# Gated cross-attention followed by a routed top-two mixture-of-experts layer

A Trainium2 kernel in raw Bass, and a series of changes to it. Each change is traced through the code, then its result is given.

The kernel takes 32 sequences in eight groups of four and walks 13 × 4 steps, written (g, k) below; each engine's `step` handles the sequence or group that its lag selects. TensorE forms projections, scores and transposes in PSUM, ScalarE copies and exponentiates, VectorE reduces, normalises and routes, and GPSIMD builds masked operands and issues indirect DMAs. Each group's normalised rows go into one of two boxes of `xr`, with destinations in `posi`, and eight sends scatter them into `rows`; a later loop runs the experts over slots of 128 rows. Each engine executes its own instruction list, and semaphores such as `s_q`, `s_v`, `s_pos`, `s_xr` and `s_send` order buffers that pass between engines.

## The inputs

The reference program's inputs, by name, type and shape:

~~~text
x: float32 [32, 128, 128]
ctx_2048: float32 [32, 128, 256]
mask_BxS2_fk1: float32 [32, 128]
g_xattn: float32 [1]
g_ffn: float32 [1]
L0_xattn_W_src: float32 [256, 256]
L0_xattn_b_src: float32 [256]
L0_xattn_W_tgt: float32 [128, 128]
L0_xattn_b_tgt: float32 [128]
L0_xattn_W_out: float32 [128, 256]
L0_xattn_b_out: float32 [128]
L0_ffn_router_w: float32 [8, 128]
L0_ffn_w1: float32 [8, 128, 512]
L0_ffn_w2: float32 [8, 512, 128]
~~~

## The kernel

This version passes the check below. Parts that the changes do not touch are left out, as marked.

~~~python
from contextlib import ExitStack
import concourse.bass as bass
from concourse import mybir
F32 = mybir.dt.float32
BF16 = mybir.dt.bfloat16
U32 = mybir.dt.uint32
I32 = mybir.dt.int32
F32R = mybir.dt.float32r
ALU = mybir.AluOpType
ACT = mybir.ActivationFunctionType
AX = mybir.AxisListType
BATCH = 32
T = 128
D = 128
SRC = 256
FCH = SRC // 128
HEADS = 8
HD = D // HEADS
HALF = HEADS // 2
VPAD = 32
EXPERTS = 8
HID = 512
HCH = HID // 128
GROUP = 4
GROUPS = BATCH // GROUP
EPS = 1e-5
SCALE = float(HD) ** -0.5
MASKED = 1e30
LAG_PROJ = 4
LAG_SCORE = 5
LAG_ST = 6
LAG_PV = 7
LAG_O = 8
LAG_OUT = 3
LAG_ROUTE = 4
LAG_SEND = 5
DRAINED = GROUPS + LAG_SEND
ROW = D + 2
CAP = BATCH * T
REGION = CAP + 128
PICKS = 2 * BATCH * T
RING = 8
XRING = 4
LAG_UP = 1
LAG_DOWN = 2
SLOTS = PICKS // 128 + EXPERTS - 1
SPARE = SLOTS - PICKS // 128
NOWHERE = 1 << 20
SENDS = (range(0), range(0, 3), range(3, 6), range(6, 8))
KQ = 4
def each_step(eng, body):
    for g in range(DRAINED):
        for k in range(GROUP):
            body(g, k)
def sequence(g, k, lag):
    n = GROUP * g + (k - lag)
    if isinstance(n, int) and not 0 <= n < BATCH:
        return None
    return n
def group(g, lag):
    n = g - lag
    if isinstance(n, int) and not 0 <= n < GROUPS:
        return None
    return n
def outbox(G):
    return G % 2, G // 2
def each_slot(eng, body):
    for r in range(RING):
        body(0, r)
    with eng.Fori(1, SLOTS // RING) as q:
        for r in range(RING):
            body(q, r)
    for n in range(SLOTS // RING * RING, SLOTS + LAG_DOWN):
        body(n // RING, n % RING)
def slot_of(q, r, lag):
    j = RING * q + (r - lag)
    if isinstance(j, int) and not 0 <= j < SLOTS:
        return None
    return j
def wait(eng, sem, value):
    if not isinstance(value, int) or value > 0:
        eng.wait_ge(sem, value)
def gated_cross_attention_moe(nc, x, ctxT, mask, weights, vectors, w1, w2, ident_c, tables_c,
                              integers_c, rows, picked, out):
    with ExitStack() as stack:
        def sb(name, shape, dt=F32):
            return stack.enter_context(nc.sbuf_tensor(name, shape, dt))
        def bank(name, cols=512):
            return stack.enter_context(nc.psum_tensor(name, [128, cols], F32))
        def sem(name):
            return stack.enter_context(nc.semaphore(name))
# ... lines 92 to 116 left out
        wout_g = sb("wout_g", [128, 2, D])
        bout_g = sb("bout_g", [128, D])
        tgates = sb("tgates", [128, 2])
        w1s = sb("w1s", [128, EXPERTS, HID])
        w2s = sb("w2s", [128, EXPERTS, HCH, D])
        maskbc = sb("maskbc", [128, BATCH * T])
        maskn = sb("maskn", [BATCH, T])
        pen = sb("pen", [128, BATCH * T], BF16)
        pencol = sb("pencol", [128, BATCH])
        headcol = sb("headcol", [128, HALF])
        kbias = sb("kbias", [128, HALF])
        negident = sb("negident", [128, 128], F32R)
        scratch = sb("scratch", [128, 32])
        pscratch = sb("pscratch", [128, 32])
        ascratch = sb("ascratch", [128, 2])
        minus_half = sb("minus_half", [128, GROUP])
        xs = sb("xs", [128, BATCH, D])
        ctxs = sb("ctxs", [128, GROUP, FCH, T])
        xn = sb("xn", [128, GROUP, D])
        xnT = sb("xnT", [128, 2, T])
        kT = sb("kT", [128, KQ, T])
        qT = sb("qT", [128, KQ, T])
        kblk = sb("kblk", [128, KQ, HALF, T])
        qblk = sb("qblk", [128, KQ, HALF, T])
        vals = sb("vals", [128, 4, HEADS, VPAD])
        probT = sb("probT", [128, 2, HEADS, T])
        rowmax = sb("rowmax", [128, KQ, HEADS], F32R)
        oT = sb("oT", [128, 2, T])
        rsum = sb("rsum", [128, 2, HEADS])
        on = sb("on", [128, GROUP, D])
        onT = sb("onT", [128, GROUP, T])
        st1 = sb("st1", [128, GROUP, 6])
        mv1 = sb("mv1", [128, GROUP, 2])
# ... lines 150 to 234 left out
        s_nm1 = sem("s_nm1")
        s_ln1 = sem("s_ln1")
        s_rs1 = sem("s_rs1")
        s_mr1 = sem("s_mr1")
        s_xn = sem("s_xn")
        s_xb = sem("s_xb")
        s_xT = sem("s_xT")
        s_xnT = sem("s_xnT")
        s_proj = sem("s_proj")
        s_kbias = sem("s_kbias")
        s_q = sem("s_q")
        s_v = sem("s_v")
        s_xo = sem("s_xo")
        s_kblk = sem("s_kblk")
        s_qblk = sem("s_qblk")
        s_sc = sem("s_sc")
        s_max = sem("s_max")
        s_st = sem("s_st")
        s_exp = sem("s_exp")
        s_pv = sem("s_pv")
        s_oT = sem("s_oT")
        s_o = sem("s_o")
        s_rsum = sem("s_rsum")
        s_on = sem("s_on")
# ... lines 259 to 293 left out
        ROUTE = 23
        SELECTED = 18
        STATS = 2 * GROUP
        POS = 5
        SEND = 16 * 2 * GROUP
        PLAN = 16
        PAD_ROWS = 3
        x_v = x.rearrange("b t d -> t b d")
        out_v = out.rearrange("b t d -> t b d")
        picked_v = picked.rearrange("(b t k) d -> t b k d", t=T, k=2)
        mask_v = mask.rearrange("b t -> (b t)").unsqueeze(0)
        M0 = 2 * GROUP * T
        ROWS = (slice(0, 64), slice(64, 128))
        def flat(ap):
            return ap.rearrange("p a b -> p (a b)")
        def heads(ap):
            return ap.rearrange("p (h s) -> p h s", h=HALF)
        def seqs(ap):
            return ap.rearrange("p (b s) -> p b s", b=GROUP)
        def experts_of(engine, first, count):
            at = (slot_exp[0:1, first:first + count] if isinstance(first, int)
                  else slot_exp[0:1, bass.ds(first, count)])
            _, values = nc.values_load_multi_w_load_instructions(
                at, engines=[engine], min_val=0, max_val=EXPERTS - 1,
                skip_runtime_bounds_check_because="the plan takes the minimum with the last expert")
            return [bass.ds(v, 1) for v in values]
        block = stack.enter_context(nc.Block())
        @block.sync
        def _(sp):
            def row_of(at, highest):
                return nc.values_load(
                    at, engines=[mybir.EngineType.SP], min_val=0, max_val=highest,
                    skip_runtime_bounds_check_because="no expert has more than CAP rows, and no "
                    "slot past an expert's last one starts behind SPARE slots of zeros")
            sp.dma_start(xs[:, 0:GROUP, :], x_v[:, 0:GROUP, :]).then_inc(s_x, 16)
            sp.dma_start(ident[:, :], ident_c).then_inc(s_ident, 16)
            sp.dma_start(wts[:, :], weights).then_inc(s_wts, 16)
            sp.dma_start(vecs[:, :], vectors.broadcast_to([128, D + 2])).then_inc(s_wts, 16)
            for b in range(2):
                sp.dma_start(ctxs[:, b, :, :], ctxT[:, b, :, :]).then_inc(s_ctx[b], 16)
            sp.dma_start(maskbc[:, 0:M0], mask_v[:, 0:M0].broadcast_to([128, M0])).then_inc(s_mask0, 16)
            sp.dma_start(tables[:, :], tables_c).then_inc(s_tables, 16)
            sp.dma_start(maskn[:, :], mask).then_inc(s_tables, 16)
# ... lines 337 to 340 left out
            sp.dma_start(integers[:, :], integers_c).then_inc(s_ints, 16)
            def loads(g, more=True, experts=False):
                if more:
                    sp.wait_ge(s_x, 16 * (g + 1))
                    sp.dma_start(xs[:, bass.ds(GROUP * (g + 1), GROUP), :],
                                 x_v[:, bass.ds(GROUP * (g + 1), GROUP), :]).then_inc(s_x, 16)
                    wait(sp, s_mask, 16 * (g - 1))
                    sp.dma_start(maskbc[:, bass.ds(GROUP * T * (g + 1), GROUP * T)],
                                 mask_v[:, bass.ds(GROUP * T * (g + 1), GROUP * T)]
                                 .broadcast_to([128, GROUP * T])).then_inc(s_mask, 16)
                for b in range(GROUP):
                    sp.wait_ge(s_proj, GROUP * g + (b - GROUP + 1))
# ... lines 353 to 381 left out
            for r in range(RING):
                sp.dma_start(xg[:, r, :], rows[bass.ds(first[r], 128), :]).then_inc(f_load[r], 16)
            def load(j, r):
                at = row_of(slot_row[0:1, j:j + 1] if isinstance(j, int)
                            else slot_row[0:1, bass.ds(j, 1)], (EXPERTS + 1) * REGION - 128)
                sp.wait_ge(f_send[r], 2 * (j - r))
                sp.dma_start(xg[:, r, :], rows[bass.ds(at, 128), :]).then_inc(f_load[r], 16)
            with sp.Fori(1, SLOTS // RING) as q:
                for r in range(RING):
# ... lines 391 to 395 left out
            for G in range(GROUPS):
                sp.dma_start(yb[G], picked_v[:, GROUP * G:GROUP * (G + 1), :, :]).then_inc(s_yb[G], 16)
            sp.wait_ge(s_out, 16 * GROUPS)
        @block.gpsimd
        def _(pool):
            nc.gpsimd.memset(minus_half[:, :], -0.5).then_inc(s_zero, 1)
            nc.gpsimd.memset(vals[:, :, :, :], 0.0).then_inc(s_zero, 1)
            pool.wait_ge(s_zero, 2)
            nc.gpsimd.memset(vals[:, :, :, HD:HD + 1], 1.0).then_inc(s_pool0, 1)
            def step(g, k):
                G = group(g, 0)
                if k == 1 and G is not None:
                    pool.wait_ge(s_ln1, G + 1)
                    wait(pool, s_xn, GROUP * G)
                    nc.gpsimd.tensor_tensor(rs1[:, :], ve1[:, :], minus_half[:, :],
                                            ALU.pow).then_inc(s_rs1, 1)
                    pool.wait_ge(s_rs1, G + 1)
                    pool.wait_ge(s_nm1, G + 1)
                    nc.gpsimd.tensor_tensor(mr1[:, :], nm1[:, :], rs1[:, :], ALU.mult).then_inc(s_mr1, 1)
                G = group(g, LAG_OUT)
                if k == 2 and G is not None:
                    pool.wait_ge(s_ln2, G + 1)
                    wait(pool, s_x2n, GROUP * G)
                    nc.gpsimd.tensor_tensor(rs2[:, :], ve2[:, :], minus_half[:, :],
                                            ALU.pow).then_inc(s_rs2, 1)
                n = sequence(g, k, LAG_PROJ)
                if n is not None:
                    r = (k - LAG_PROJ) % KQ
                    if isinstance(n, int) and n == 0:
                        pool.wait_ge(s_late, 2)
                    pool.wait_ge(s_q, n + 1)
                    wait(pool, s_st, n - 3)
                    nc.gpsimd.tensor_tensor(
                        qblk[:, r, :, :], qT[:, r, :].unsqueeze(1).broadcast_to([128, HALF, T]),
                        headcol[:, :].unsqueeze(2).broadcast_to([128, HALF, T]), ALU.mult).then_inc(s_qblk, 1)
                G = group(g, 1)
                if k == 0 and G is not None:
                    if isinstance(G, int) and G == 0:
                        pool.wait_ge(s_mask0, 16)
                    wait(pool, s_mask, 16 * (G - 1))
                    cols = bass.ds(GROUP * T * G, GROUP * T)
                    nc.gpsimd.tensor_scalar(pen[:, cols], maskbc[:, cols], -1.0, MASKED,
                                            ALU.add, ALU.mult).then_inc(s_pen, 1)
                G = group(g, LAG_SEND)
                if SENDS[k] and G is not None:
                    i = outbox(G)[0]
                    pool.wait_ge(s_pos, POS * G + POS)
                    pool.wait_ge(s_rt, ROUTE * G + ROUTE)
                    pool.wait_ge(s_xr, 2 * G + 2)
                    settled()
                    for t in SENDS[k]:
                        pick, b = divmod(t, GROUP)
                        nc.gpsimd.indirect_dma_start(
                            out=rows, out_offset=bass.IndirectOffsetOnAxis(
                                ap=posi[:, i, pick, b:b + 1], axis=0),
                            in_=xr[:, i, pick, b, :], in_offset=None).then_inc(s_send[i], 16)
                G = group(g, 0)
                if k == 3 and G is not None:
                    if isinstance(g, int) and g == 0:
                        pool.wait_ge(s_setup, 3)
                        pool.wait_ge(s_tables, 32)
                    pool.wait_ge(s_xn, GROUP * G + GROUP)
                    nc.gpsimd.tensor_tensor(
                        xs[:, bass.ds(GROUP * G, GROUP), :], xs[:, bass.ds(GROUP * G, GROUP), :],
                        bout_g[:, :].unsqueeze(1).broadcast_to([128, GROUP, D]),
                        ALU.add).then_inc(s_xb, 1)
            bound = pool.to_reg(PICKS - 1)
            carriers = []
            def settled():
                carriers.append(None)
                c = len(carriers) % 32
                return nc.gpsimd.tensor_tensor(pscratch[0:1, c:c + 1], minus_half[0:1, 0:1],
                                               minus_half[0:1, 0:1], ALU.add)
            each_step(pool, step)
            def send(j, r):
                pool.wait_ge(f_y, j + 1)
                wait(pool, f_settled, j)
                settled().then_inc(f_settled, 1)
                nc.gpsimd.indirect_dma_start(
                    out=picked, out_offset=bass.IndirectOffsetOnAxis(
                        ap=xg[:, r, D + 1:D + 2].bitcast(I32), axis=0),
                    in_=yo[:, r, :], in_offset=None, bounds_check=bound,
                    oob_is_err=False).then_inc(f_send[r], 16)
# ... lines 479 to 486 left out
        def _(act):
            act.wait_ge(s_wts, 32)
            nc.scalar.activation(tgates[:, :], gates, ACT.Tanh).then_inc(s_gate, 1)
            def normalise(G, seqs_of):
                for b in seqs_of:
                    nc.scalar.activation(
                        xn[:, b, :], xs[:, bass.ds(GROUP * G + b, 1), :].rearrange("p o d -> p (o d)"),
                        ACT.Identity, bias=mr1[:, b:b + 1], scale=rs1[:, b:b + 1]).then_inc(s_xn, 1)
            def step(g, k):
                n = sequence(g, k, LAG_PROJ)
                if n is not None:
                    act.wait_ge(s_xT, n + 1)
                    wait(act, s_proj, n - 1)
                    nc.scalar.activation(xnT[:, (k - LAG_PROJ) % 2, :], ps_xT[:, 0:T],
                                         ACT.Copy).then_inc(s_xnT, 1)
                n = sequence(g, k, LAG_ST)
                if n is not None:
                    r = (k - LAG_ST) % 2
                    if isinstance(n, int) and n == 0:
                        act.wait_ge(s_pencol, 1)
                    act.wait_ge(s_st, n + 1)
                    wait(act, s_pv, n - 1)
                    nc.scalar.activation(
                        probT[:, r, :, :].rearrange("p (i a) t -> p i (a t)", a=2),
                        ps_st[:, :].rearrange("p (i c) -> p i c", c=2 * T), ACT.Exp, scale=SCALE,
                        bias=pencol[:, bass.ds(n, 1)]).then_inc(s_exp, 1)
                G = group(g, LAG_OUT)
                if k == 0 and G is not None:
                    act.wait_ge(s_onTp, G + 1)
                    wait(act, s_oproj, G)
                    nc.scalar.activation(flat(onT[:, :, :]), ps_tail[:, :], ACT.Copy).then_inc(s_onT, 1)
                n = sequence(g, k, LAG_PROJ)
                if n is not None:
                    act.wait_ge(s_proj, n + 1)
                    wait(act, s_st, n - 3)
                    nc.scalar.activation(kT[:, (k - LAG_PROJ) % KQ, :], ps_proj[:, 0:T], ACT.Identity,
                                         bias=bkey)
                    if isinstance(n, int) and n == 0:
                        act.wait_ge(s_kbias, 1)
                    for j in range(HALF):
                        last = nc.scalar.activation(
                            kblk[:, (k - LAG_PROJ) % KQ, j, :], ps_proj[:, 0:T], ACT.Identity,
                            scale=headcol[:, j:j + 1], bias=kbias[:, j:j + 1])
                    last.then_inc(s_kblk, 1)
                    wait(act, s_pv, n - 3)
                    nc.scalar.activation(
                        vals[:, (k - LAG_PROJ) % 4, :, 0:HD],
                        ps_proj[:, 2 * T:3 * T].rearrange("p (h c) -> p h c", c=HD),
                        ACT.Copy).then_inc(s_v, 1)
                G = group(g, LAG_ROUTE)
                if k == 0 and G is not None:
                    act.wait_ge(s_x2Tp, G + 1)
                    wait(act, s_lg, G)
                    nc.scalar.activation(flat(x2nT[:, :, :]), ps_tail[:, :],
                                         ACT.Copy).then_inc(s_x2nT, 1)
                n = sequence(g, k, LAG_PV)
                if n is not None:
                    act.wait_ge(s_pv, n + 1)
                    wait(act, s_o, n)
                    nc.scalar.activation(flat(oT[:, :, :]), ps_o[:, 0:2 * T], ACT.Copy).then_inc(s_oT, 1)
                G = group(g, LAG_ROUTE)
                if k == 2 and G is not None:
                    act.wait_ge(s_rt, ROUTE * G + 2)
                    nc.scalar.activation(flat(lexp[:, :, :]), flat(lcen[:, :, :]),
                                         ACT.Exp).then_inc(s_lexp, 1)
                G = group(g, LAG_ROUTE)
                if k == 1 and G is not None:
                    box, used = outbox(G)
                    wait(act, s_send[box], SEND * used)
                    for i in range(2):
                        nc.scalar.activation(xr[:, box, i, :, 0:D], x2n[:, :, :],
                                             ACT.Copy).then_inc(s_xr, 1)
                G = group(g, 0)
                if k == 2 and G is not None:
                    act.wait_ge(s_mr1, G + 1)
                    wait(act, s_xT, GROUP * (G - 1) + 3)
                    normalise(G, range(3))
                if k == 3 and G is not None:
                    wait(act, s_xT, GROUP * G)
                    normalise(G, range(3, GROUP))
            each_step(act, step)
            nc.scalar.activation(ascratch[:, :], tgates[:, :], ACT.Gelu)
            def work(q, r):
                j = slot_of(q, r, 0)
                if j is not None:
                    act.wait_ge(f_xT, j + 1)
                    wait(act, f_up, j - XRING + 1)
                    nc.scalar.activation(xt[:, r % XRING, :], ps_x[r % 2][:, 0:128],
                                         ACT.Copy).then_inc(f_xt, 1)
                j = slot_of(q, r, LAG_UP)
                if j is not None:
                    i = (r - LAG_UP) % 2
                    act.wait_ge(f_up, j + 1)
                    wait(act, f_down, j - 1)
                    nc.scalar.activation(hid[:, i, :, :], heads(ps_score[i][:, :]),
                                         ACT.Gelu).then_inc(f_gelu, 1)
            each_slot(act, work)
            for G in range(GROUPS):
                act.wait_ge(s_y2, G + 1)
                act.dma_start(out_v[:, GROUP * G:GROUP * (G + 1), :],
                              xs[:, GROUP * G:GROUP * (G + 1), :]).then_inc(s_out, 16)
        @block.vector
        def _(dve):
            carriers = []
            def settled():
                carriers.append(None)
                c = len(carriers) % 32
                nc.vector.memset(scratch[:, c:c + 1], 0.0)
            def statistics(G, s, st, mv, ve, nm, done, used):
# ... lines 596 to 604 left out
                dve.wait_ge(s, STATS * G + STATS)
                nc.vector.tensor_scalar(nm[:, :], mv[:, :, 0], -1.0, None, ALU.mult).then_inc(done[0], 1)
                nc.vector.tensor_scalar(ve[:, :], mv[:, :, 1], EPS, None, ALU.add).then_inc(done[1], 1)
            def early_setup():
                dve.wait_ge(s_gate, 1)
                nc.vector.tensor_scalar(flat(wout_g[:, :, :]), wout, tgates[:, 0:1], None,
                                        ALU.mult).then_inc(s_setup, 1)
                nc.vector.tensor_scalar(bout_g[:, :], bout, tgates[:, 0:1], None,
                                        ALU.mult).then_inc(s_setup, 1)
                dve.wait_ge(s_tables, 32)
                dve.wait_ge(s_ident, 16)
                nc.vector.memset(ones_b[:, :], 1.0).then_inc(s_ones, 1)
                nc.vector.tensor_reduce(headcol[:, :], headmask.rearrange("p (i a) -> p a i", a=HALF), AX.X,
                                        ALU.add).then_inc(s_late, 1)
                nc.vector.tensor_scalar(negident[:, :], ident[:, :], -1.0, None, ALU.mult).then_inc(s_late, 1)
                dve.wait_ge(s_late, 1)
                nc.vector.tensor_scalar(kbias[:, :], headcol[:, :], bkey, None, ALU.mult).then_inc(s_kbias, 1)
                dve.wait_ge(s_maskT, 1)
                nc.vector.tensor_scalar(pencol[:, :], ps_tail[:, D:D + BATCH], -1.0, MASKED,
                                        ALU.add, ALU.mult).then_inc(s_pencol, 1)
                dve.wait_ge(s_bias, 1)
                dve.wait_ge(s_setup, 2)
                nc.vector.tensor_tensor(bout_g[:, :], bout_g[:, :], ps_tail[:, 0:D],
                                        ALU.add).then_inc(s_setup, 1)
            def late_setup():
                nc.vector.memset(padrow[:, 0:D], 0.0).then_inc(s_pad0, 1)
                nc.vector.memset(before[:, :], 0.0).then_inc(s_late, 1)
                nc.vector.memset(rsum[:, :, :], 1.0).then_inc(s_late, 1)
                dve.wait_ge(s_tables, 32)
                dve.wait_ge(s_ints, 16)
                nc.vector.tensor_copy(padrow[:, D:ROW].bitcast(I32), padmeta).then_inc(s_pad0, 1)
                nc.vector.tensor_copy(strict_b[:, :], strict).then_inc(s_late, 1)
                nc.vector.tensor_scalar(regions[:, :], iota8, float(REGION), None, ALU.mult).then_inc(s_late, 1)
                dve.wait_ge(s_late, 6)
                settled()
            def routing(G):
                at = [0]
                def then(ins):
                    at[0] += 1
                    ins.then_inc(s_rt, 1)
                def done(count):
                    dve.wait_ge(s_rt, ROUTE * G + count)
                def per_expert(ap):
                    return ap.unsqueeze(2).broadcast_to([128, GROUP, EXPERTS])
                def first():
                    logits = seqs(ps_tail[:, :])[:, :, 0:EXPERTS]
                    dve.wait_ge(s_lg, G + 1)
# ... lines 652 to 686 left out
                def third():
                    done(17)
                    then(nc.vector.reciprocal(tinv[:, :], tsum[:, :]))
                    done(18)
                    then(nc.vector.tensor_reduce(picks[:, :], sel_b[:, :, :].rearrange("p b e -> p e b"),
                                                 AX.X, ALU.add))
                    done(19)
                    then(nc.vector.tensor_scalar(tw[:, :], tinv[:, :], tgates[:, 1:2], None, ALU.mult))
                    done(21)
                    assert at[0] == 21
                return first, second, third
            def label(G):
                box, used = outbox(G)
                wait(dve, s_send[box], SEND * used)
                nc.vector.tensor_copy(
                    xr[:, box, :, :, D + 1].bitcast(I32),
                    dest[:, bass.ds(GROUP * G, GROUP), :].rearrange("p b k -> p k b")).then_inc(s_rt, 1)
                dve.wait_ge(s_rt, ROUTE * G + 21)
                nc.vector.tensor_tensor(
                    xr[:, box, :, :, D].rearrange("p k b -> p b k"), topp[:, :, :],
                    tw[:, :].unsqueeze(2).broadcast_to([128, GROUP, 2]), ALU.mult).then_inc(s_rt, 1)
                dve.wait_ge(s_rt, ROUTE * G + ROUTE)
            def place_picks(G):
                dve.wait_ge(s_rank, G + 1)
                nc.vector.tensor_tensor(
                    place[:, :, :], ps_tail[:, 0:GROUP * EXPERTS].rearrange("p (b e) -> p b e", b=GROUP),
                    regions[:, :].unsqueeze(1).broadcast_to([128, GROUP, EXPERTS]),
                    ALU.add).then_inc(s_pos, 1)
            def position(G):
                dve.wait_ge(s_pos, POS * G + 1)
                nc.vector.tensor_tensor(
                    placed[:, :, :, :], sel[:, :, :, :],
                    place[:, :, :].unsqueeze(1).broadcast_to([128, 2, GROUP, EXPERTS]),
                    ALU.mult).then_inc(s_pos, 1)
                nc.vector.tensor_tensor(before[:, :], before[:, :], picks[:, :], ALU.add).then_inc(s_pos, 1)
                dve.wait_ge(s_pos, POS * G + 2)
                nc.vector.tensor_reduce(pos[:, :, :], placed[:, :, :, :], AX.X, ALU.add).then_inc(s_pos, 1)
                box, used = outbox(G)
                wait(dve, s_send[box], SEND * used)
                dve.wait_ge(s_pos, POS * G + 4)
                nc.vector.tensor_copy(posi[:, box, :, :], pos[:, :, :]).then_inc(s_pos, 1)
            def plan():
                at = [0]
                def then(ins):
                    at[0] += 1
                    ins.then_inc(s_plan, 1)
                    dve.wait_ge(s_plan, at[0])
# ... lines 734 to 754 left out
                then(nc.vector.tensor_tensor(srow[:, :], iota[:, 0:SLOTS], sgone[:, :], ALU.subtract))
                then(nc.vector.tensor_scalar(sgone[:, :], srow[:, :], 128.0, None, ALU.mult))
                then(nc.vector.scalar_tensor_tensor(slot_row[:, :], sexp[:, :], float(REGION),
                                                    sgone[:, :], ALU.mult, ALU.add))
                then(nc.vector.tensor_scalar(slot_exp[:, :], sexp[:, :], float(EXPERTS - 1), None,
                                             ALU.min))
                assert at[0] == PLAN
            parts = []
            def step(g, k):
                G = group(g, LAG_SEND)
                if k == 0 and G is not None:
                    place_picks(G)
                n = sequence(g, k, LAG_SCORE)
                if n is not None:
                    dve.wait_ge(s_sc, n + 1)
                    wait(dve, s_st, n - 3)
                    nc.vector.tensor_reduce(
                        rowmax[:, (k - LAG_SCORE) % KQ, :],
                        ps_ts[:, :].rearrange("p (h s) -> p h s", h=HEADS), AX.X,
                        ALU.max).then_inc(s_max, 1)
                n = sequence(g, k, LAG_O)
                if n is not None:
# ... lines 777 to 783 left out
                    nc.vector.tensor_tensor(
                        on[:, (k - LAG_O) % GROUP, :].rearrange("p (h c) -> p h c", c=HD),
                        o3[:, :, 0:HD], rsum[:, r, :].unsqueeze(2).broadcast_to([128, HEADS, HD]),
                        ALU.mult).then_inc(s_on, 1)
                if k == 3 and group(g, LAG_ROUTE) is not None:
                    parts[1]()
# ... lines 790 to 792 left out
                if n is not None:
# ... lines 794 to 797 left out
                        wait(dve, s_mask, 16 * (g - 2))
                    dve.wait_ge(s_v, n + 1)
                    wait(dve, s_st, n - 3)
                    nc.vector.scalar_tensor_tensor(
                        qT[:, (k - LAG_PROJ) % KQ, :], ps_proj[:, T:2 * T], bqry, maskbc[:, cols],
                        ALU.add, ALU.mult).then_inc(s_q, 1)
                    dve.wait_ge(s_xb, g)
                    x1 = xs[:, bass.ds(n, 1), :].rearrange("p o d -> p (o d)")
                    nc.vector.tensor_tensor(x1, ps_proj[:, 3 * T:4 * T], x1, ALU.add).then_inc(s_xo, 1)
                G = group(g, LAG_SEND)
                if k == 0 and G is not None:
                    label(G)
                    position(G)
                G = group(g, LAG_OUT)
                if k == 3 and G is not None:
                    dve.wait_ge(s_rs2, G + 1)
                    dve.wait_ge(s_nm2, G + 1)
                    wait(dve, s_x2Tp, G)
                    wait(dve, s_xr, 2 * G)
                    for b in range(GROUP):
                        nc.vector.tensor_scalar(
                            x2n[:, b, :],
                            xs[:, bass.ds(GROUP * G + b, 1), :].rearrange("p o d -> p (o d)"),
                            nm2[:, b:b + 1], rs2[:, b:b + 1], ALU.add, ALU.mult).then_inc(s_x2n, 1)
                G = group(g, 0)
                if k == 0 and G is not None:
                    dve.wait_ge(s_x, 16 * (G + 1))
                    statistics(G, s_st1, st1, mv1, ve1, nm1, (s_nm1, s_ln1), s_xn)
                G = group(g, LAG_OUT)
# ... lines 827 to 833 left out
                G = group(g, LAG_ROUTE)
# ... lines 835 to 845 left out
            def work(q, r):
# ... lines 847 to 857 left out
                if j is not None:
# ... lines 859 to 861 left out
                    nc.vector.tensor_scalar(yo[:, i, :], ps_y[i % 2][:, 0:D], xg[:, i, D:D + 1], None,
                                            ALU.mult).then_inc(f_y, 1)
            each_slot(dve, work)
            for G in range(GROUPS):
# ... lines 866 to 871 left out
        def _(pe):
            pe.wait_ge(s_setup, 1)
            nc.tensor.matmul(ps_tail[:, 0:D], bval.broadcast_to([128, 128]), wout_g[:, 1, :],
                             start=True, stop=True).then_inc(s_bias, 1)
            pe.wait_ge(s_ident, 16)
            pe.wait_ge(s_tables, 32)
            nc.tensor.transpose(ps_tail[:, D:D + BATCH], maskn[:, :], ident[0:BATCH, 0:BATCH]
                                ).then_inc(s_maskT, 1)
            def step(g, k):
                n = sequence(g, k, LAG_PROJ)
                if n is not None:
                    pe.wait_ge(s_xn, n + 1)
                    wait(pe, s_xnT, n)
                    nc.tensor.transpose(ps_xT[:, 0:T], xn[:, (k - LAG_PROJ) % GROUP, :],
                                        ident[:, :]).then_inc(s_xT, 1)
                n = sequence(g, k, LAG_ST)
                if n is not None:
                    r = (k - LAG_ST) % KQ
                    pe.wait_ge(s_max, n + 1)
                    pe.wait_ge(s_qblk, n + 1)
                    wait(pe, s_exp, n)
                    for h, rows_of in enumerate(ROWS):
                        nc.tensor.matmul(ps_st[:, 512 * h:512 * (h + 1)], kT[rows_of, r, :],
                                         qblk[rows_of, r, :, :], start=True, stop=False)
                    for h in range(HEADS):
                        last = nc.tensor.matmul(ps_st[:, h * T:(h + 1) * T],
                                                rowmax[:, r, h:h + 1].broadcast_to([128, 128]),
                                                negident[:, :], start=False, stop=h % HALF == HALF - 1)
                    last.then_inc(s_st, 1)
                n = sequence(g, k, LAG_SCORE)
                if n is not None:
                    r = (k - LAG_SCORE) % KQ
                    pe.wait_ge(s_kblk, n + 1)
                    pe.wait_ge(s_q, n + 1)
                    if isinstance(n, int) and n == 0:
                        pe.wait_ge(s_ones, 1)
                    wait(pe, s_pen, g - (LAG_SCORE - k + GROUP - 1) // GROUP + 1)
                    wait(pe, s_max, n)
                    for h, rows_of in enumerate(ROWS):
                        nc.tensor.matmul(ps_ts[:, 512 * h:512 * (h + 1)], qT[rows_of, r, :],
                                         kblk[rows_of, r, :, :], start=True, stop=False)
                    for h, rows_of in enumerate(ROWS):
                        first = 64 * h
                        last = nc.tensor.matmul(
                            ps_ts[:, 512 * h:512 * (h + 1)], ones_b[first:first + 1, :],
                            pen[first:first + 1, bass.ds(n * T, T)].unsqueeze(1).broadcast_to([1, HALF, T]),
                            start=False, stop=True)
                    last.then_inc(s_sc, 1)
                G = group(g, LAG_OUT)
                if k == 0 and G is not None:
                    pe.wait_ge(s_on, GROUP * G + GROUP)
                    wait(pe, s_pos, POS * (G - 2) + 1)
                    for b in range(GROUP):
                        last = nc.tensor.transpose(ps_tail[:, b * T:(b + 1) * T], on[:, b, :], ident[:, :])
                    last.then_inc(s_onTp, 1)
                n = sequence(g, k, LAG_O)
                if n is not None:
                    pe.wait_ge(s_oT, n + 1)
                    for h in range(2):
                        last = nc.tensor.transpose(ps_o[:, h * T:(h + 1) * T], oT[:, h, :], ident[:, :])
                    last.then_inc(s_o, 1)
                n = sequence(g, k, LAG_PROJ)
                if n is not None:
# ... lines 935 to 946 left out
                    nc.tensor.matmul(ps_proj[:, 3 * T:4 * T], xnT[:, r, :], wout_g[:, 0, :],
                                     start=True, stop=True).then_inc(s_proj, 1)
                G = group(g, LAG_ROUTE)
                if k == 0 and G is not None:
                    pe.wait_ge(s_x2n, GROUP * G + GROUP)
                    pe.wait_ge(s_onT, min(G + 2, GROUPS) if isinstance(G, int) else G + 2)
                    wait(pe, s_pos, POS * (G - 1) + 1)
                    for b in range(GROUP):
                        last = nc.tensor.transpose(ps_tail[:, b * T:(b + 1) * T], x2n[:, b, :], ident[:, :])
                    last.then_inc(s_x2Tp, 1)
                G = group(g, LAG_OUT)
                if k == 1 and G is not None:
# ... lines 959 to 964 left out
                G = group(g, LAG_ROUTE)
# ... lines 966 to 987 left out
                G = group(g, LAG_ROUTE)
# ... lines 989 to 1018 left out
                def expert(lag):
                    return turn["experts"][r - lag - turn["first"]]
# ... lines 1021 to 1049 left out
def kernel(x, ctx_2048, mask_BxS2_fk1, g_xattn, g_ffn, L0_xattn_W_src, L0_xattn_b_src,
# ... lines 1051 to 1059 left out
    def chunks(a):
        return np.concatenate([a[:128], a[128:]], axis=1)
    dest = np.arange(PICKS, dtype=np.int32).reshape(BATCH, T, 2).transpose(1, 0, 2).reshape(T, -1)
    arrays = {
# ... lines 1064 to 1072 left out
        "tables_c": np.concatenate([
            np.kron(np.eye(HEADS), np.ones((HD, 1))), np.tile(np.arange(SLOTS + EXPERTS), (128, 1)),
            np.triu(np.ones((128, 128)), 1),
            np.tile(np.tril(np.ones((EXPERTS, EXPERTS))).reshape(1, -1), (128, 1))],
            axis=1).astype(np.float32),
        "integers_c": np.concatenate([dest, np.tile(np.array([0, NOWHERE], np.int32), (128, 1))], axis=1),
# ... lines 1079 to 1081 left out
    args = {k: nc.dram_tensor(k, a.shape, mybir.dt.from_np(a.dtype), kind="ExternalInput").ap()
            for k, a in arrays.items()}
    out = nc.dram_tensor("out", [BATCH, T, D], F32, kind="ExternalOutput").ap()
    rows = nc.dram_tensor("rows", [(EXPERTS + 1) * REGION, ROW], F32, kind="Internal").ap()
    picked = nc.dram_tensor("picked", [PICKS, D], F32, kind="Internal").ap()
# ... lines 1087 to 1090 left out
~~~

## The check

Each version is built for the chip and then run in the instruction-level simulator with its race detector on. The run must end, and the outputs must be finite and agree with the reference within bounds. A version can fail by a data race (a PSUM bank conflict among them), a semaphore race, a deadlock, NaN or inf, wrong values, a read of memory that it has not written, or a refusal by the build. The simulator fills memory that was never written with NaN and refuses most reads of bytes that still belong to an earlier tile.

## Change 1, to the kernel above

This one passes the check and is taken as given; some later changes start from it.

~~~diff
--- before.py
+++ after.py
@@ -46,7 +46,7 @@
 SLOTS = PICKS // 128 + EXPERTS - 1
 SPARE = SLOTS - PICKS // 128
 NOWHERE = 1 << 20
-SENDS = (range(0), range(0, 3), range(3, 6), range(6, 8))
+SENDS = (range(0, 3), range(3, 6), range(6, 8), range(0))
 KQ = 4
 def each_step(eng, body):
     for g in range(DRAINED):
@@ -124,7 +124,6 @@
         pen = sb("pen", [128, BATCH * T], BF16)
         pencol = sb("pencol", [128, BATCH])
         headcol = sb("headcol", [128, HALF])
-        kbias = sb("kbias", [128, HALF])
         negident = sb("negident", [128, 128], F32R)
         scratch = sb("scratch", [128, 32])
         pscratch = sb("pscratch", [128, 32])
@@ -241,7 +240,7 @@
         s_xT = sem("s_xT")
         s_xnT = sem("s_xnT")
         s_proj = sem("s_proj")
-        s_kbias = sem("s_kbias")
+        s_k = sem("s_k")
         s_q = sem("s_q")
         s_v = sem("s_v")
         s_xo = sem("s_xo")
@@ -423,6 +422,11 @@
                     r = (k - LAG_PROJ) % KQ
                     if isinstance(n, int) and n == 0:
                         pool.wait_ge(s_late, 2)
+                    pool.wait_ge(s_k, n + 1)
+                    wait(pool, s_sc, n - 3)
+                    nc.gpsimd.tensor_tensor(
+                        kblk[:, r, :, :], kT[:, r, :].unsqueeze(1).broadcast_to([128, HALF, T]),
+                        headcol[:, :].unsqueeze(2).broadcast_to([128, HALF, T]), ALU.mult).then_inc(s_kblk, 1)
                     pool.wait_ge(s_q, n + 1)
                     wait(pool, s_st, n - 3)
                     nc.gpsimd.tensor_tensor(
@@ -520,14 +524,7 @@
                     act.wait_ge(s_proj, n + 1)
                     wait(act, s_st, n - 3)
                     nc.scalar.activation(kT[:, (k - LAG_PROJ) % KQ, :], ps_proj[:, 0:T], ACT.Identity,
-                                         bias=bkey)
-                    if isinstance(n, int) and n == 0:
-                        act.wait_ge(s_kbias, 1)
-                    for j in range(HALF):
-                        last = nc.scalar.activation(
-                            kblk[:, (k - LAG_PROJ) % KQ, j, :], ps_proj[:, 0:T], ACT.Identity,
-                            scale=headcol[:, j:j + 1], bias=kbias[:, j:j + 1])
-                    last.then_inc(s_kblk, 1)
+                                         bias=bkey).then_inc(s_k, 1)
                     wait(act, s_pv, n - 3)
                     nc.scalar.activation(
                         vals[:, (k - LAG_PROJ) % 4, :, 0:HD],
@@ -550,7 +547,7 @@
                     nc.scalar.activation(flat(lexp[:, :, :]), flat(lcen[:, :, :]),
                                          ACT.Exp).then_inc(s_lexp, 1)
                 G = group(g, LAG_ROUTE)
-                if k == 1 and G is not None:
+                if k == 3 and G is not None:
                     box, used = outbox(G)
                     wait(act, s_send[box], SEND * used)
                     for i in range(2):
@@ -617,8 +614,6 @@
                 nc.vector.tensor_reduce(headcol[:, :], headmask.rearrange("p (i a) -> p a i", a=HALF), AX.X,
                                         ALU.add).then_inc(s_late, 1)
                 nc.vector.tensor_scalar(negident[:, :], ident[:, :], -1.0, None, ALU.mult).then_inc(s_late, 1)
-                dve.wait_ge(s_late, 1)
-                nc.vector.tensor_scalar(kbias[:, :], headcol[:, :], bkey, None, ALU.mult).then_inc(s_kbias, 1)
                 dve.wait_ge(s_maskT, 1)
                 nc.vector.tensor_scalar(pencol[:, :], ps_tail[:, D:D + BATCH], -1.0, MASKED,
                                         ALU.add, ALU.mult).then_inc(s_pencol, 1)
@@ -761,9 +756,6 @@
                 assert at[0] == PLAN
             parts = []
             def step(g, k):
-                G = group(g, LAG_SEND)
-                if k == 0 and G is not None:
-                    place_picks(G)
                 n = sequence(g, k, LAG_SCORE)
                 if n is not None:
                     dve.wait_ge(s_sc, n + 1)
@@ -804,8 +796,9 @@
                     dve.wait_ge(s_xb, g)
                     x1 = xs[:, bass.ds(n, 1), :].rearrange("p o d -> p (o d)")
                     nc.vector.tensor_tensor(x1, ps_proj[:, 3 * T:4 * T], x1, ALU.add).then_inc(s_xo, 1)
-                G = group(g, LAG_SEND)
-                if k == 0 and G is not None:
+                G = group(g, LAG_ROUTE)
+                if k == 3 and G is not None:
+                    place_picks(G)
                     label(G)
                     position(G)
                 G = group(g, LAG_OUT)
~~~

## Change 2, on top of change 1

~~~diff
--- before.py
+++ after.py
@@ -63,7 +63,11 @@
         return None
     return n
 def outbox(G):
-    return G % 2, G // 2
+    shared = GROUPS - LAG_ROUTE
+    if not isinstance(G, int) or G <= shared:
+        return 0, G
+    i = (G - shared) % 2
+    return i, (G - shared - i) // 2 + (shared if i == 0 else 0)
 def each_slot(eng, body):
     for r in range(RING):
         body(0, r)
@@ -123,7 +127,7 @@
         maskn = sb("maskn", [BATCH, T])
         pen = sb("pen", [128, BATCH * T], BF16)
         pencol = sb("pencol", [128, BATCH])
-        headcol = sb("headcol", [128, HALF])
+        parity = sb("parity", [128, 2])
         negident = sb("negident", [128, 128], F32R)
         scratch = sb("scratch", [128, 32])
         pscratch = sb("pscratch", [128, 32])
@@ -135,8 +139,8 @@
         xnT = sb("xnT", [128, 2, T])
         kT = sb("kT", [128, KQ, T])
         qT = sb("qT", [128, KQ, T])
-        kblk = sb("kblk", [128, KQ, HALF, T])
-        qblk = sb("qblk", [128, KQ, HALF, T])
+        keo = sb("keo", [128, KQ, 2, T])
+        qeo = sb("qeo", [128, KQ, 2, T])
         vals = sb("vals", [128, 4, HEADS, VPAD])
         probT = sb("probT", [128, 2, HEADS, T])
         rowmax = sb("rowmax", [128, KQ, HEADS], F32R)
@@ -244,8 +248,8 @@
         s_q = sem("s_q")
         s_v = sem("s_v")
         s_xo = sem("s_xo")
-        s_kblk = sem("s_kblk")
-        s_qblk = sem("s_qblk")
+        s_keo = sem("s_keo")
+        s_qeo = sem("s_qeo")
         s_sc = sem("s_sc")
         s_max = sem("s_max")
         s_st = sem("s_st")
@@ -302,7 +306,7 @@
         picked_v = picked.rearrange("(b t k) d -> t b k d", t=T, k=2)
         mask_v = mask.rearrange("b t -> (b t)").unsqueeze(0)
         M0 = 2 * GROUP * T
-        ROWS = (slice(0, 64), slice(64, 128))
+        PAIRS = (0, 2, 1, 3)
         def flat(ap):
             return ap.rearrange("p a b -> p (a b)")
         def heads(ap):
@@ -425,13 +429,13 @@
                     pool.wait_ge(s_k, n + 1)
                     wait(pool, s_sc, n - 3)
                     nc.gpsimd.tensor_tensor(
-                        kblk[:, r, :, :], kT[:, r, :].unsqueeze(1).broadcast_to([128, HALF, T]),
-                        headcol[:, :].unsqueeze(2).broadcast_to([128, HALF, T]), ALU.mult).then_inc(s_kblk, 1)
+                        keo[:, r, :, :], kT[:, r, :].unsqueeze(1).broadcast_to([128, 2, T]),
+                        parity[:, :].unsqueeze(2).broadcast_to([128, 2, T]), ALU.mult).then_inc(s_keo, 1)
                     pool.wait_ge(s_q, n + 1)
                     wait(pool, s_st, n - 3)
                     nc.gpsimd.tensor_tensor(
-                        qblk[:, r, :, :], qT[:, r, :].unsqueeze(1).broadcast_to([128, HALF, T]),
-                        headcol[:, :].unsqueeze(2).broadcast_to([128, HALF, T]), ALU.mult).then_inc(s_qblk, 1)
+                        qeo[:, r, :, :], qT[:, r, :].unsqueeze(1).broadcast_to([128, 2, T]),
+                        parity[:, :].unsqueeze(2).broadcast_to([128, 2, T]), ALU.mult).then_inc(s_qeo, 1)
                 G = group(g, 1)
                 if k == 0 and G is not None:
                     if isinstance(G, int) and G == 0:
@@ -611,7 +615,7 @@
                 dve.wait_ge(s_tables, 32)
                 dve.wait_ge(s_ident, 16)
                 nc.vector.memset(ones_b[:, :], 1.0).then_inc(s_ones, 1)
-                nc.vector.tensor_reduce(headcol[:, :], headmask.rearrange("p (i a) -> p a i", a=HALF), AX.X,
+                nc.vector.tensor_reduce(parity[:, :], headmask.rearrange("p (i a) -> p a i", a=2), AX.X,
                                         ALU.add).then_inc(s_late, 1)
                 nc.vector.tensor_scalar(negident[:, :], ident[:, :], -1.0, None, ALU.mult).then_inc(s_late, 1)
                 dve.wait_ge(s_maskT, 1)
@@ -881,11 +885,11 @@
                 if n is not None:
                     r = (k - LAG_ST) % KQ
                     pe.wait_ge(s_max, n + 1)
-                    pe.wait_ge(s_qblk, n + 1)
+                    pe.wait_ge(s_qeo, n + 1)
                     wait(pe, s_exp, n)
-                    for h, rows_of in enumerate(ROWS):
-                        nc.tensor.matmul(ps_st[:, 512 * h:512 * (h + 1)], kT[rows_of, r, :],
-                                         qblk[rows_of, r, :, :], start=True, stop=False)
+                    for i in PAIRS:
+                        nc.tensor.matmul(ps_st[:, 256 * i:256 * (i + 1)], kT[32 * i:32 * i + 32, r, :],
+                                         qeo[32 * i:32 * i + 32, r, :, :], start=(i % 2 == 0), stop=False)
                     for h in range(HEADS):
                         last = nc.tensor.matmul(ps_st[:, h * T:(h + 1) * T],
                                                 rowmax[:, r, h:h + 1].broadcast_to([128, 128]),
@@ -894,21 +898,20 @@
                 n = sequence(g, k, LAG_SCORE)
                 if n is not None:
                     r = (k - LAG_SCORE) % KQ
-                    pe.wait_ge(s_kblk, n + 1)
+                    pe.wait_ge(s_keo, n + 1)
                     pe.wait_ge(s_q, n + 1)
                     if isinstance(n, int) and n == 0:
                         pe.wait_ge(s_ones, 1)
                     wait(pe, s_pen, g - (LAG_SCORE - k + GROUP - 1) // GROUP + 1)
                     wait(pe, s_max, n)
-                    for h, rows_of in enumerate(ROWS):
-                        nc.tensor.matmul(ps_ts[:, 512 * h:512 * (h + 1)], qT[rows_of, r, :],
-                                         kblk[rows_of, r, :, :], start=True, stop=False)
-                    for h, rows_of in enumerate(ROWS):
-                        first = 64 * h
+                    for i in PAIRS:
+                        nc.tensor.matmul(ps_ts[:, 256 * i:256 * (i + 1)], qT[32 * i:32 * i + 32, r, :],
+                                         keo[32 * i:32 * i + 32, r, :, :], start=(i % 2 == 0), stop=False)
+                    for i in PAIRS:
                         last = nc.tensor.matmul(
-                            ps_ts[:, 512 * h:512 * (h + 1)], ones_b[first:first + 1, :],
-                            pen[first:first + 1, bass.ds(n * T, T)].unsqueeze(1).broadcast_to([1, HALF, T]),
-                            start=False, stop=True)
+                            ps_ts[:, 256 * i:256 * (i + 1)], ones_b[32 * i:32 * i + 1, :],
+                            pen[32 * i:32 * i + 1, bass.ds(n * T, T)].unsqueeze(1).broadcast_to([1, 2, T]),
+                            start=False, stop=(i % 2 == 1))
                     last.then_inc(s_sc, 1)
                 G = group(g, LAG_OUT)
                 if k == 0 and G is not None:
~~~

The change makes `outbox` give the first five groups box 0, and replaces `kblk` and `qblk` with two-head `keo` and `qeo` in 32-row matmuls. Two things are to be checked: whether pairs 1 and 3, with `start` false, meet cleared written-bits in their columns, and whether the sends from box 0 complete without anything ScalarE or VectorE does after waiting on `s_send`.

Pair `i` writes columns `256 * i:256 * (i + 1)`. A bank holds 512 fp32 columns, so pairs 0 and 1 share one bank and pairs 2 and 3 the next. In the order `PAIRS = (0, 2, 1, 3)`, pairs 0 and 2 clear the bits of their whole bank on all 128 output partitions, so pairs 1 and 3 meet cleared bits. Group G − 1 is sent at (G + 4, 0) to (G + 4, 2), while `label`, `position` and the `xr` copies wait only at (G + 4, 3). Both places hold.

The operands `qT[32 * i:32 * i + 32, r, :]` put pairs 0 and 1 in row tiles at partitions 0 and 32, with no wait inside the loop. The Trainium skill (TensorE: Matmul & The Clock Gate) states that such tiles run concurrently; the Trainium skill (PSUM — Partial Sum Buffer) states that two row tiles writing one bank and quadrant collide.

For sequence 0, pair 1 therefore writes the bank of `ps_ts` that pair 0 is writing, unordered. `ps_st` repeats the fault, but `LAG_ST` is 6 against `LAG_SCORE` 5.

Verdict: it fails with a data race.

Result: the version failed with a data race.

~~~text
PsumBankConflict: PSUM bank conflict (core 0): PE WRITE(ps_ts) and the earlier PE WRITE(ps_ts) both use PSUM bank 0, partitions 0-31, and nothing orders them: the earlier instruction is PE instruction #11 and engine PE is only synchronized with PE instructions through #9. PSUM collision: two Tensor Engine matmuls from different row tiles (stationary operands at SBUF partitions 0 and 32, tiling mode 32x128) write the same PSUM bank quadrant (partitions 0-127 and 0-127) without ordering. The PE array runs different row tiles of one tiling mode concurrently; on trn2 this is NRT error 1004 (PSUM_COLLISION) at 4 or more fp32 columns per matmul and silently wrong sums at 1-2 columns. Order the two with a semaphore wait, or put them on different banks. (neuron-cc's scheduler fences such pairs, in a pass concourse does not run; Tile serializes the accesses to each PSUM bank.)
[cut]
~~~

## Change 3, on top of change 1

~~~diff
--- before.py
+++ after.py
@@ -46,7 +46,7 @@
 SLOTS = PICKS // 128 + EXPERTS - 1
 SPARE = SLOTS - PICKS // 128
 NOWHERE = 1 << 20
-SENDS = (range(0, 3), range(3, 6), range(6, 8), range(0))
+SENDS = (range(0), range(0, 3), range(3, 6), range(6, 8))
 KQ = 4
 def each_step(eng, body):
     for g in range(DRAINED):
@@ -63,7 +63,11 @@
         return None
     return n
 def outbox(G):
-    return G % 2, G // 2
+    shared = GROUPS - LAG_ROUTE
+    if not isinstance(G, int) or G <= shared:
+        return 0, G
+    i = (G - shared) % 2
+    return i, (G - shared - i) // 2 + (shared if i == 0 else 0)
 def each_slot(eng, body):
     for r in range(RING):
         body(0, r)
~~~

The change moves the sends to `k` 1–3 and makes `outbox` give groups 0 to 4 box 0 before alternating. Two things are to be checked: whether GPSIMD reaches the previous group's last sends at `k == 3` without anything ScalarE issues after its `xr` wait on `s_send`, and whether it reaches them without anything VectorE issues after the same wait in `label`.

Group G − 1 sends its last two parts at (G + 4, 3), where ScalarE waits on `s_send` for group G. GPSIMD first builds `kblk` and `qblk` for n = 4G + 15, waiting for `s_k` and `s_q` at n + 1. ScalarE issues the `kT` activation and the `vals` copy of that sequence ahead of its `xr` copies in the same step. The `s_sc` and `s_st` values of n − 3 come from matmuls issued three and two steps earlier. `s_xr` need only be 2G, raised at (G + 3, 3). The `xb` add, which needs the later `normalise`, follows the sends. Nothing behind ScalarE's wait is needed.

VectorE issues `qT`, which raises `s_q`, before `place_picks` and `label`. The sends ask for `s_pos` at 5G and `s_rt` at 23G, raised by group G − 1's `label` and `position` at (G + 3, 3). Nothing behind VectorE's wait is needed either.

`outbox` asks for 128 to 512 in groups 1 to 4, 640 in group 6 and 128 from box 1 in group 7. Each value equals 128 for every earlier group in that box.

Verdict: it passes the check.

Result: the version passed the check.

## Change 4, on top of change 3

~~~diff
--- before.py
+++ after.py
@@ -46,7 +46,7 @@
 SLOTS = PICKS // 128 + EXPERTS - 1
 SPARE = SLOTS - PICKS // 128
 NOWHERE = 1 << 20
-SENDS = (range(0), range(0, 3), range(3, 6), range(6, 8))
+SENDS = (range(0, 3), range(3, 6), range(6, 8), range(0))
 KQ = 4
 def each_step(eng, body):
     for g in range(DRAINED):
@@ -760,6 +760,9 @@
                 assert at[0] == PLAN
             parts = []
             def step(g, k):
+                G = group(g, LAG_SEND)
+                if k == 0 and G is not None:
+                    place_picks(G)
                 n = sequence(g, k, LAG_SCORE)
                 if n is not None:
                     dve.wait_ge(s_sc, n + 1)
@@ -800,9 +803,8 @@
                     dve.wait_ge(s_xb, g)
                     x1 = xs[:, bass.ds(n, 1), :].rearrange("p o d -> p (o d)")
                     nc.vector.tensor_tensor(x1, ps_proj[:, 3 * T:4 * T], x1, ALU.add).then_inc(s_xo, 1)
-                G = group(g, LAG_ROUTE)
-                if k == 3 and G is not None:
-                    place_picks(G)
+                G = group(g, LAG_SEND)
+                if k == 0 and G is not None:
                     label(G)
                     position(G)
                 G = group(g, LAG_OUT)
~~~

The change moves the sends to `k` 0–2 and returns `place_picks`, `label` and `position` to `k == 0` under `LAG_SEND`. Two things are to be checked: whether VectorE raises `s_pos` and `s_rt` at `k == 0` without anything GPSIMD issues after its first sends' waits, and whether `place_picks` reads the ranks in `ps_tail` before TensorE overwrites them.

At step (G + 5, 0) GPSIMD's first sends ask for `s_pos` at 5G + 5 and `s_rt` at 23G + 23. VectorE raises these in `place_picks`, `label` and `position` of that step. `label` needs 128G on `s_send[0]` for groups 1 to 4, from sends issued at (G + 4, 0) to (G + 4, 2). `dve.wait_ge(s_xb, g)` needs the add of (g − 1, 3), and TensorE's scores need `kblk` built at (g − 1, 3). The `vals` copy behind `s_v` follows `act.wait_ge(s_onTp, G + 1)`, whose transposes need `s_on` from VectorE's work up to (g − 1, 3) and `place_picks`, the first work of VectorE's step. Nothing here lies behind the sends' waits.

`place_picks` makes the first of five `s_pos` increments per group. At (g, 0) TensorE transposes `on` for group g − 3 behind `wait(pe, s_pos, POS * (G - 2) + 1)`, and `x2n` for group g − 4 behind `wait(pe, s_pos, POS * (G - 1) + 1)`. Both come to 5(g − 5) + 1, the increment of `place_picks` for group g − 5. Both writes of `ps_tail` therefore follow the read of its ranks.

Verdict: it passes the check.

Result: the version passed the check.

## Change 5, on top of change 3

~~~diff
--- before.py
+++ after.py
@@ -46,7 +46,7 @@
 SLOTS = PICKS // 128 + EXPERTS - 1
 SPARE = SLOTS - PICKS // 128
 NOWHERE = 1 << 20
-SENDS = (range(0), range(0, 3), range(3, 6), range(6, 8))
+SENDS = (range(0, 3), range(3, 6), range(6, 8), range(0))
 KQ = 4
 def each_step(eng, body):
     for g in range(DRAINED):
@@ -551,7 +551,7 @@
                     nc.scalar.activation(flat(lexp[:, :, :]), flat(lcen[:, :, :]),
                                          ACT.Exp).then_inc(s_lexp, 1)
                 G = group(g, LAG_ROUTE)
-                if k == 3 and G is not None:
+                if k == 1 and G is not None:
                     box, used = outbox(G)
                     wait(act, s_send[box], SEND * used)
                     for i in range(2):
~~~

The change moves the sends to `k` 0–2 and the ScalarE copies of `x2n` into `xr` from `k == 3` to `k == 1`. Two things are to be checked: whether VectorE's `label` and `position` at `k == 3` refill box 0 only after its sends complete, and whether GPSIMD can issue the previous group's sends at `k == 2` while ScalarE waits on `s_send` at `k == 1`.

`label` and `position` for group 1 stand at (5, 3), each behind `wait(dve, s_send[box], SEND * used)` with box 0 and one use, so 128. Group 0's eight sends add 16 each, and no other group has used that box. VectorE therefore refills box 0 only after all eight have completed; that place holds.

ScalarE now meets `wait(act, s_send[box], SEND * used)` for group 1 at (5, 1), also for 128. `SENDS` gives group 0 three sends at (5, 0), three at (5, 1) and two at (5, 2). Those of (5, 1) need `s_k` and `s_q` at 18, and ScalarE issues `kT` and `vals` for n = 17 ahead of its wait, so six sends go out: 6 × 16 = 96.

At (5, 2) GPSIMD meets `pool.wait_ge(s_k, n + 1)` with n = 18 before the last two sends, so it needs 19. The nineteenth increment belongs to ScalarE's `kT` activation in (5, 2), behind the wait of (5, 1). ScalarE holds `s_k` at 18 until two more sends complete, and GPSIMD holds those two until `s_k` is 19.

Verdict: it deadlocks.

Result: the version deadlocked.

~~~text
DeadlockException: Deadlock detected!
simulate(): machine quiescent with 7 timeline(s) still parked — deadlock:
  Core 0: ACT waits for PL, PL waits for ACT.
  The program has branches, so an instruction said to be still to come may never run.
  Core 0: ACT is stuck at I-1508 (Activation, kernel.py:558): s_send0 (Sem166) is 96 and must be >= 128. PL I-739 (DMACopy, kernel.py:456) would add 16, but comes 7 instructions after I-728, where PL is stuck; 41 more instructions would add to it.
  Core 0: PL is stuck at I-728 (EventSemaphore, just before kernel.py:431): s_k (Sem134) is 18 and must be >= 19. ACT I-1518 (Activation, kernel.py:530) would add 1, but comes 7 instructions after I-1508, where ACT is stuck; 13 more instructions would add to it.
[cut]
~~~
